# A change to a kernel

A Trainium2 kernel in Tile for eight cores. Each change is traced through the code before it is run; then its result is given, and at the end why.

## The inputs

From the reference program:

~~~python
kernel_name = 'mk_seq_preln_d1_jaxref_r4_a8d051'
~~~

The reference program's inputs, by name, type and shape, before any split over the cores:

~~~text
L0_attn_x: bfloat16 [4, 2048, 256]
L0_attn_ln_g: bfloat16 [256]
L0_attn_ln_b: bfloat16 [256]
L0_attn_h1_w1: bfloat16 [256, 1024]
L0_attn_h1_b1: bfloat16 [1024]
L0_attn_h1_w2: bfloat16 [1024, 256]
L0_attn_h1_b2: bfloat16 [256]
L0_attn_h2_w1: bfloat16 [256, 1024]
L0_attn_h2_b1: bfloat16 [1024]
L0_attn_h2_w2: bfloat16 [1024, 256]
L0_attn_h2_b2: bfloat16 [256]
L0_attn_fm_w1: bfloat16 [256, 1024]
L0_attn_fm_b1: bfloat16 [1024]
L0_attn_fm_w2: bfloat16 [1024, 256]
L0_attn_fm_b2: bfloat16 [256]
L0_ffn_routing_W: bfloat16 [8, 256]
L0_ffn_expert_bias: bfloat16 [8]
L0_ffn_sW1: bfloat16 [256, 128]
L0_ffn_sb1: bfloat16 [128]
L0_ffn_sW2: bfloat16 [128, 256]
L0_ffn_sb2: bfloat16 [256]
L0_ffn_rW1: bfloat16 [8, 256, 128]
L0_ffn_rb1: bfloat16 [8, 128]
L0_ffn_rW2: bfloat16 [8, 128, 256]
L0_ffn_rb2: bfloat16 [8, 256]
~~~

## The kernel

This version passes the check below.

~~~python
import numpy as np
import concourse.tile as tile
from concourse import bass, mybir
from concourse.libnrt import PhysicalAddress, get_dma_mask_from_physical, logical_to_physical_core_id
F32 = mybir.dt.float32
BF16 = mybir.dt.bfloat16
ACTF = mybir.ActivationFunctionType
ALU = mybir.AluOpType
ENG = mybir.EngineType
GROUPS = [list(range(8))]
EPS = 1e-5
NODE = 128
PHYS = [[logical_to_physical_core_id(lg, par, trn_type="TRN2") for lg in range(NODE)] for par in range(2)]
LOGICAL = [{ph: lg for lg, ph in enumerate(m)} for m in PHYS]
def input_shard_spec():
    return {"L0_attn_x": (("core_a", "core_b"), "hbm", None)}
def point_to_point(tc, cc, sem, dst_of, src, target_of, ranks_of):
    for arm in tc.SwitchCoreId([ENG.Pool], n=4 * NODE):
        par = arm.node_id_4 & 1
        lg = LOGICAL[par][arm.pa.phys]
        rank = lg % 8
        phys = lambda r: PHYS[par][lg - rank + r]
        t = target_of(rank)
        if t is not None:
            pa = PhysicalAddress.from_phys(phys(t))
            cc.remote_dma(dst_of(rank), src, remote_sem=sem, pid=pa.pnc, routing_id=arm.pa.rid,
                          dma_engine_mask=get_dma_mask_from_physical(phys(rank), phys(t)))
        else:
            cc.wait_entry_barrier(synchronizes=[src])
        senders = ranks_of(rank)
        if senders:
            inc = sum(bin(get_dma_mask_from_physical(phys(s), phys(rank))).count("1") for s in senders)
            cc.wait_inc(sem, inc, acquire=[dst_of(s) for s in senders])
def kernel(tc, ins, outs):
    nc = tc.nc
    x_d = ins["L0_attn_x"].rearrange("a t d -> (a t) d")
    out_d = outs[0].rearrange("b s d -> (b s) d")
    D, DI, T, NT, C, NC = 256, 1024, 1024, 8, 512, 2
    TPC = C // 128
    g = lambda k: ins["L0_" + k][:]
    with (
        tc.sbuf_pool(name="const", bufs=1) as cp,
        tc.sbuf_pool(name="work", bufs=2) as wp,
        tc.psum_pool(name="psum", bufs=1) as pp,
        tc.manual_schedule(engines={ENG.PE, ENG.Activation}),
    ):
        x_sb = cp.tile([128, NT, D], BF16, name="x_sb")
        def load_x(lo, hi, eng=None):
            (eng or nc.sync).dma_start(out=x_sb[:, lo:hi, :],
                                       in_=x_d[128 * lo : 128 * hi, :].rearrange("(j p) d -> p j d", p=128))
        load_x(0, 2)
        load_x(2, 4)
        rows_a = cp.tile([12, 128], BF16, name="rows_a")
        def load_row(eng, r, k, n):
            eng.dma_start(out=rows_a[r : r + n, :], in_=g(k).rearrange("(n p) -> n p", p=128))
        nc.scalar.preload_act_table_set("gelu_and_others")
        load_row(nc.scalar, 0, "attn_ln_g", 2)
        load_row(nc.scalar, 2, "attn_ln_b", 2)
        load_row(nc.gpsimd, 4, "attn_h2_b1", 8)
        def follow(inst, behind):
            tc.add_manual_dep(inst.ins, behind.ins.name, mybir.DependencyInfo(mybir.DependencyClass.NoSync, mybir.DependencyReason.DATA))
            return inst
        w1, w2 = {}, {}
        def load_w1(nm):
            w1[nm] = cp.tile([128, 2, DI], BF16, name=f"w1_{nm}")
            nc.sync.dma_start(out=w1[nm][:], in_=g(f"attn_{nm}_w1").rearrange("(k p) n -> p k n", p=128))
        def load_w2(nm):
            w2[nm] = cp.tile([128, 8, D], BF16, name=f"w2_{nm}")
            nc.sync.dma_start(out=w2[nm][:], in_=g(f"attn_{nm}_w2").rearrange("(k p) n -> p k n", p=128))
        warm = cp.tile([128, C], BF16, name="warm")
        nc.vector.memset(warm[:], 0.0)
        ident = cp.tile([128, 128], BF16, name="ident")
        nc.gpsimd.memset(ident[:], 1.0)
        nc.gpsimd.affine_select(out=ident[:], in_=ident[:], pattern=[[-1, 128]], compare_op=ALU.is_equal,
                                fill=0.0, base=0, channel_multiplier=1)
        mhalf = cp.tile([128, 8], F32, name="mhalf")
        nc.gpsimd.memset(mhalf[:], -0.5)
        def ps_misc(shape, dt, name):
            return pp.tile(shape, dt, name=name, tag="misc", bufs=2)
        def ps_l1(name):
            return pp.tile([128, C], F32, name=name, tag="l1", bufs=4)
        def ps_acc(name):
            return pp.tile([128, 2, D], F32, name=name, tag="acc", bufs=2)
        wps = ps_misc([128, C], F32, "wps")
        for _ in range(12):
            nc.tensor.matmul(wps[:], lhsT=warm[:, 0:128], rhs=warm[:], start=True, stop=True)
        ca_ps = ps_misc([128, 12], BF16, "ca_ps")
        nc.tensor.transpose(ca_ps[:], rows_a[:], ident[0:12, 0:12])
        ca = cp.tile([128, 12], F32, name="ca")
        nc.vector.tensor_copy(out=ca[:], in_=ca_ps[:])
        load_w1("h2")
        load_x(4, 8)
        def bcast(nm, vec):
            t = cp.tile([128, D], BF16, name=nm)
            nc.sync.dma_start(out=t[:], in_=vec.unsqueeze(0).to_broadcast([128, D]))
            return t
        load_w2("h2")
        g_bc = bcast("g_bc", g("attn_ln_g"))
        b_bc = bcast("b_bc", g("attn_ln_b"))
        h2b2_bc = bcast("h2b2_bc", g("attn_h2_b2"))
        NB = 28
        rows = cp.tile([NB, 128], BF16, name="rows")
        ofs = {}
        r = 0
        for k, n in (("attn_h1_b1", 8), ("attn_h1_b2", 2), ("attn_fm_b1", 8), ("ffn_sb1", 1), ("ffn_rb1", 8)):
            v = g(k)
            if len(v.shape) == 1:
                v = v.rearrange("(n p) -> n p", p=128)
            nc.sync.dma_start(out=rows[r : r + n, :], in_=v)
            ofs[k] = r
            r += n
        NB_USED = r
        rw_rows = cp.tile([8, D], BF16, name="rw_rows")
        nc.sync.dma_start(out=rw_rows[:], in_=g("ffn_routing_W"))
        load_w1("h1")
        load_w2("h1")
        fmb2_bc = bcast("fmb2_bc", g("attn_fm_b2"))
        load_w1("fm")
        load_w2("fm")
        ew1 = cp.tile([128, 2, 9, 128], BF16, name="ew1")
        for k in range(2):
            nc.sync.dma_start(out=ew1[:, k, 0:8, :], in_=g("ffn_rW1")[:, 128 * k : 128 * k + 128, :].rearrange("e p h -> p e h"))
        nc.sync.dma_start(out=ew1[:, :, 8, :], in_=g("ffn_sW1").rearrange("(k p) h -> p k h", p=128))
        ew2 = cp.tile([128, 9, D], BF16, name="ew2")
        nc.sync.dma_start(out=ew2[:, 0:8, :], in_=g("ffn_rW2").rearrange("e p d -> p e d"))
        nc.sync.dma_start(out=ew2[:, 8, :], in_=g("ffn_sW2"))
        eb2 = cp.tile([128, D], BF16, name="eb2")
        dmask = cp.tile([128, 128], BF16, name="dmask")
        ebias = cp.tile([128, 8], BF16, name="ebias")
        nc.sync.dma_start(out=ebias[:], in_=g("ffn_expert_bias").unsqueeze(0).to_broadcast([128, 8]))
        cf_pad = [cp.tile([128, TPC, 128], BF16, name=f"cf_pad{c}") for c in range(NC)]
        S_in = cp.tile([128, 2 * D], BF16, name="S_in")
        PIECES = [(0, 2), (2, 2), (4, 1), (5, 1), (6, 1), (7, 1)]
        every = [cp.tile([128, 7, n * D], BF16, name=f"every{j}") for j, n in PIECES]
        def clear_buffers(behind):
            follow(nc.vector.memset(S_in[:], 0.0), behind)
            for e in every:
                follow(nc.vector.memset(e[:], 0.0), behind)
            for t in cf_pad:
                follow(nc.vector.memset(t[:], 0.0), behind)
                nc.vector.memset(t[:, :, 8:9], 1.0)
        def late_constants(behind):
            follow(nc.gpsimd.memset(dmask[:], 1.0), behind)
            nc.gpsimd.affine_select(out=dmask[:], in_=dmask[:], pattern=[[1, 128]], compare_op=ALU.is_ge,
                                    fill=0.0, base=0, channel_multiplier=-1)
            follow(nc.gpsimd.memset(eb2[:], 0.0), behind)
            nc.sync.dma_start(out=eb2[0:8, :], in_=g("ffn_rb2"))
            nc.sync.dma_start(out=eb2[8:9, :], in_=g("ffn_sb2").unsqueeze(0))
        def mean_var(src, name):
            n = len(src)
            mv = wp.tile([128, n, 2], F32, name="mv_" + name)
            for j, s in enumerate(src):
                st = wp.tile([128, 6], F32, name="st_" + name, bufs=4)
                nc.vector.bn_stats(out=st[:], in_=s)
                nc.vector.bn_aggr(out=mv[:, j, :], in_=st[:])
            return mv
        def stats(src, name):
            n = len(src)
            mv = mean_var(src, name)
            rs = wp.tile([128, n], F32, name="rs_" + name)
            nc.vector.tensor_scalar(out=rs[:], in0=mv[:, :, 1], scalar1=EPS, scalar2=None, op0=ALU.add)
            nc.gpsimd.tensor_tensor(out=rs[:], in0=rs[:], in1=mhalf[:, 0:n], op=ALU.pow)
            return mv, rs
        def norm(out, src, mean, rstd):
            nc.vector.tensor_scalar(out=out, in0=src, scalar1=mean, scalar2=rstd, op0=ALU.subtract, op1=ALU.mult)
        def transpose_cols(dst, src_tiles, lo, affine=False, on_act=()):
            w = 128 * len(src_tiles)
            for k in range(2):
                tp = ps_misc([128, C], BF16, "tp")
                for j, s in enumerate(src_tiles):
                    nc.tensor.transpose(tp[:, 128 * j : 128 * j + 128], s[:, 128 * k : 128 * k + 128], ident[:])
                o = dst[:, k, lo : lo + w]
                if k in on_act:
                    if affine:
                        nc.scalar.activation(out=o, in_=tp[:, 0:w], func=ACTF.Identity, scale=ca[:, k : k + 1], bias=ca[:, 2 + k : 3 + k])
                    else:
                        nc.scalar.copy(out=o, in_=tp[:, 0:w])
                elif affine:
                    nc.vector.tensor_scalar(out=o, in0=tp[:, 0:w], scalar1=ca[:, k : k + 1], scalar2=ca[:, 2 + k : 3 + k],
                                            op0=ALU.mult, op1=ALU.add)
                else:
                    nc.vector.tensor_copy(out=o, in_=tp[:, 0:w])
        cols = cp.tile([128, NB], F32, name="cols")
        def col(k, i):
            if k == "attn_h2_b1":
                return ca[:, 4 + i : 5 + i]
            return cols[:, ofs[k] + i : ofs[k] + i + 1]
        def mlp_l1(nm, rhsT, c, h=None, lo=0, hi=C):
            if h is None:
                h = wp.tile([128, 9, C], BF16, name="h", bufs=3)
            for m in range(8):
                ps = ps_l1("l1")
                for k in range(2):
                    nc.tensor.matmul(ps[:, lo:hi], lhsT=w1[nm][:, k, 128 * m : 128 * m + 128], rhs=rhsT[:, k, c * C + lo : c * C + hi],
                                     start=(k == 0), stop=(k == 1))
                nc.scalar.activation(out=h[:, m, lo:hi], in_=ps[:, lo:hi], func=ACTF.Gelu, bias=col(f"attn_{nm}_b1", m))
            return h
        def l2_pair(h, wt, jj, evac, ks=range(8), pre=None):
            ps = ps_acc("acc")
            for q in range(2):
                i = 2 * jj + q
                first = True
                if pre is not None:
                    pre(ps[:, q, :], i)
                    first = False
                for k in ks:
                    nc.tensor.matmul(ps[:, q, :], lhsT=h[:, k, 128 * i : 128 * i + 128], rhs=wt[:, k, :], start=first, stop=(k == ks[-1]))
                    first = False
            evac(jj, ps)
        def l2_quad(h, wt, evac, ks=range(8)):
            pss = [ps_acc("accq") for _ in range(2)]
            for k in ks:
                for i in range(TPC):
                    nc.tensor.matmul(pss[i // 2][:, i % 2, :], lhsT=h[:, k, 128 * i : 128 * i + 128], rhs=wt[:, k, :],
                                     start=(k == ks[0] and i % 2 == 0), stop=(k == ks[-1]), skip_group_check=True)
            for jj in range(2):
                evac(jj, pss[jj])
        xh = cp.tile([128, NT, D], BF16, name="xh")
        n_tok = cp.tile([128, NT, D], BF16, name="n_tok")
        nT = cp.tile([128, 2, T], BF16, name="nT")
        xhb = cp.tile([128, NT, D], BF16, name="xhb")
        base = cp.tile([128, NT, D], BF16, name="base")
        mvx = cp.tile([128, NT, 2], F32, name="mvx")
        zs = {}
        def first_ln(lo, hi, on_act=()):
            n = hi - lo
            for j in range(lo, hi):
                st = wp.tile([128, 6], F32, name="st_x", bufs=4)
                nc.vector.bn_stats(out=st[:], in_=x_sb[:, j, :])
                nc.vector.bn_aggr(out=mvx[:, j, :], in_=st[:])
            rs = wp.tile([128, n], F32, name="rs_x")
            nc.vector.tensor_scalar(out=rs[:], in0=mvx[:, lo:hi, 1], scalar1=1.0 + EPS, scalar2=EPS * EPS, op0=ALU.mult, op1=ALU.add)
            pw = nc.gpsimd.tensor_tensor(out=rs[:], in0=rs[:], in1=mhalf[:, 0:n], op=ALU.pow)
            for i, j in enumerate(range(lo, hi)):
                z = wp.tile([128, D], BF16, name="z", bufs=8)
                norm(z[:], x_sb[:, j, :], mvx[:, j, 0:1], rs[:, i : i + 1])
                zs[j] = z
            transpose_cols(nT, [zs[j] for j in range(lo, hi)], 128 * lo, True, on_act)
            return pw
        def n_tokens(behind):
            for j in range(NT):
                follow(nc.gpsimd.tensor_tensor(out=n_tok[:, j, :], in0=zs[j][:], in1=g_bc[:], op=ALU.mult), behind)
                nc.gpsimd.tensor_tensor(out=n_tok[:, j, :], in0=n_tok[:, j, :], in1=b_bc[:], op=ALU.add)
        def residuals():
            rs = wp.tile([128, NT], F32, name="rs_xh")
            nc.vector.tensor_scalar(out=rs[:], in0=mvx[:, :, 1], scalar1=EPS, scalar2=None, op0=ALU.add)
            nc.gpsimd.tensor_tensor(out=rs[:], in0=rs[:], in1=mhalf[:, 0:NT], op=ALU.pow)
            for j in range(NT):
                norm(xh[:, j, :], x_sb[:, j, :], mvx[:, j, 0:1], rs[:, j : j + 1])
            for j in range(NT):
                nc.gpsimd.tensor_tensor(out=xhb[:, j, :], in0=xh[:, j, :], in1=b_bc[:], op=ALU.add)
            for j in range(NT):
                nc.gpsimd.tensor_tensor(out=base[:, j, :], in0=x_sb[:, j, :], in1=xh[:, j, :], op=ALU.add)
                nc.gpsimd.tensor_tensor(out=base[:, j, :], in0=base[:, j, :], in1=fmb2_bc[:], op=ALU.add)
        W2t = cp.tile([128, NT, D], BF16, name="W2t", tag="W2t_out")
        W2T = cp.tile([128, 2, T], BF16, name="W2T")
        W1T = cp.tile([128, 2, T], BF16, name="W1T")
        w2_done = []
        def w2_evac(c):
            def f(jj, ps):
                j = TPC * c + 2 * jj
                w2_done.append(nc.vector.tensor_tensor(out=W2t[:, j : j + 2, :], in0=ps[:], in1=h2b2_bc[:].unsqueeze(1).to_broadcast([128, 2, D]), op=ALU.add))
            return f
        def state(c):
            ps = ps_acc("acc_s")
            for k in range(2):
                for i in range(TPC):
                    j = TPC * c + i
                    nc.tensor.matmul(ps[:, k, :], lhsT=W2t[:, j, 128 * k : 128 * k + 128], rhs=n_tok[:, j, :],
                                     start=(i == 0), stop=(i == TPC - 1))
            return ps
        def w1_l2(h, c):
            pss = [ps_acc("acc_w1") for _ in range(2)]
            for k in range(8):
                for m in range(2):
                    nc.tensor.matmul(pss[m][:].rearrange("p a b -> p (a b)"), lhsT=w2["h1"][:, k, 128 * m : 128 * m + 128], rhs=h[:, k, 0:C],
                                     start=(k == 0), stop=(k == 7))
            for m in range(2):
                o, p = W1T[:, m, c * C : (c + 1) * C], pss[m][:].rearrange("p a b -> p (a b)")
                if m == 0:
                    nc.scalar.activation(out=o, in_=p, func=ACTF.Identity, bias=col("attn_h1_b2", m))
                else:
                    nc.vector.tensor_scalar(out=o, in0=p, scalar1=col("attn_h1_b2", m), scalar2=None, op0=ALU.add)
        gt = cp.tile([128, NT, D], BF16, name="gt")
        uT = cp.tile([128, 2, T], BF16, name="uT")
        Sp = [cp.tile([128, 2, D], BF16, name=f"Sp{c}") for c in range(NC)]
        def attn_scores(c):
            W3 = []
            for i in range(TPC):
                j = TPC * c + i
                w = C - 128 * i
                ps = ps_l1("l1_w3")
                for k in range(2):
                    nc.tensor.matmul(ps[:, 0:w], lhsT=W2T[:, k, 128 * j : 128 * j + 128], rhs=W1T[:, k, 128 * j : 128 * j + w],
                                     start=(k == 0), stop=(k == 1))
                t = wp.tile([128, C], BF16, name="W3s", bufs=8)
                nc.vector.tensor_tensor(out=t[:, 0:128], in0=ps[:, 0:128], in1=dmask[:], op=ALU.mult)
                if w > 128:
                    nc.scalar.copy(out=t[:, 128:w], in_=ps[:, 128:w])
                W3.append(t)
            return W3
        def attn_out(c, W3):
            for jj in range(TPC // 2):
                ps = ps_acc("acc_t")
                for q in range(2):
                    i = 2 * jj + q
                    j = TPC * c + i
                    for k in range(2):
                        nc.tensor.matmul(ps[:, q, :], lhsT=W1T[:, k, 128 * j : 128 * j + 128], rhs=Sp[c][:, k, :], start=(k == 0), stop=False)
                    for s in range(i + 1):
                        nc.tensor.matmul(ps[:, q, :], lhsT=W3[s][:, 128 * (i - s) : 128 * (i - s) + 128], rhs=n_tok[:, TPC * c + s, :],
                                         start=False, stop=(s == i))
                nc.scalar.activation(out=gt[:, TPC * c + 2 * jj : TPC * c + 2 * jj + 2, :], in_=ps[:], func=ACTF.Gelu)
        us = {}
        def chain1(c, jj):
            j = TPC * c + 2 * jj
            mv, rs = stats([gt[:, j + i, :] for i in range(2)], "t")
            x1 = wp.tile([128, 2, D], BF16, name="x1", bufs=4)
            for i in range(2):
                norm(x1[:, i, :], gt[:, j + i, :], mv[:, i, 0:1], rs[:, i : i + 1])
            nc.vector.tensor_tensor(out=x1[:], in0=x1[:], in1=g_bc[:].unsqueeze(1).to_broadcast([128, 2, D]), op=ALU.mult)
            nc.vector.tensor_tensor(out=x1[:], in0=x1[:], in1=xhb[:, j : j + 2, :], op=ALU.add)
            mv, rs = stats([x1[:, i, :] for i in range(2)], "x1")
            for i in range(2):
                u = wp.tile([128, D], BF16, name="u", bufs=8)
                norm(u[:], x1[:, i, :], mv[:, i, 0:1], rs[:, i : i + 1])
                us[j + i] = u
        x2 = cp.tile([128, NT, D], BF16, name="x2")
        xnT = cp.tile([128, 2, T], BF16, name="xnT")
        xs = {}
        def x2_evac(c):
            def f(jj, ps):
                j = TPC * c + 2 * jj
                nc.vector.tensor_tensor(out=x2[:, j : j + 2, :], in0=ps[:], in1=base[:, j : j + 2, :], op=ALU.add)
                mv, rs = stats([x2[:, j + i, :] for i in range(2)], "x2")
                for i in range(2):
                    t = wp.tile([128, D], BF16, name="xn", bufs=8)
                    norm(t[:], x2[:, j + i, :], mv[:, i, 0:1], rs[:, i : i + 1])
                    xs[j + i] = t
            return f
        rwT = cp.tile([128, 2, 8], BF16, name="rwT")
        def router(c):
            lp = ps_misc([128, TPC, 8], F32, "lp")
            for i in range(TPC):
                j = TPC * c + i
                for k in range(2):
                    nc.tensor.matmul(lp[:, i, :], lhsT=xnT[:, k, 128 * j : 128 * j + 128], rhs=rwT[:, k, :], start=(k == 0), stop=(k == 1))
            lg = wp.tile([128, TPC, 8], F32, name="lg")
            nc.vector.tensor_tensor(out=lg[:], in0=lp[:], in1=ebias[:].unsqueeze(1).to_broadcast([128, TPC, 8]), op=ALU.add)
            sp = wp.tile([128, TPC, 8], F32, name="sp")
            rl = wp.tile([128, TPC, 8], F32, name="rl")
            nc.vector.tensor_scalar(out=rl[:], in0=lg[:], scalar1=0.0, scalar2=None, op0=ALU.max)
            nc.vector.scalar_tensor_tensor(out=sp[:], in0=rl[:], scalar=-2.0, in1=lg[:], op0=ALU.mult, op1=ALU.add)
            nc.scalar.activation(out=sp[:], in_=sp[:], func=ACTF.Exp)
            nc.scalar.activation(out=sp[:], in_=sp[:], func=ACTF.Ln, bias=1.0)
            nc.vector.tensor_tensor(out=sp[:], in0=sp[:], in1=rl[:], op=ALU.add)
            nc.vector.tensor_scalar(out=sp[:], in0=sp[:], scalar1=2.0 ** -64, scalar2=None, op0=ALU.max)
            nc.scalar.activation(out=sp[:], in_=sp[:], func=ACTF.Ln)
            act = wp.tile([128, TPC, 8], F32, name="act")
            nc.scalar.activation(out=act[:], in_=sp[:], func=ACTF.Exp, scale=0.5)
            m8 = wp.tile([128, TPC, 8], F32, name="m8")
            rep = wp.tile([128, TPC, 8], F32, name="rep")
            for i in range(TPC):
                nc.vector.max(out=m8[:, i, :], in_=lg[:, i, :])
            nc.vector.memset(m8[:, :, 2:8], -3.0e38)
            for i in range(TPC):
                nc.vector.match_replace(out=rep[:, i, :], in_to_replace=m8[:, i, :], in_values=lg[:, i, :], imm_value=-3.2e38)
            nc.vector.tensor_tensor(out=rep[:], in0=rep[:], in1=lg[:], op=ALU.not_equal)
            cfp = cf_pad[c][:].rearrange("p i (q e) -> p i q e", q=4)[:, :, :, 0:8]
            nc.vector.tensor_tensor(out=cfp, in0=act[:].unsqueeze(2).to_broadcast([128, TPC, 4, 8]),
                                    in1=rep[:].unsqueeze(2).to_broadcast([128, TPC, 4, 8]), op=ALU.mult)
        def router_T(c):
            cp_ps = ps_misc([128, C], BF16, "cp_ps")
            for i in range(TPC):
                nc.tensor.transpose(cp_ps[:, 128 * i : 128 * i + 128], cf_pad[c][:, i, :], ident[:])
            cfT = wp.tile([128, C], BF16, name="cfT")
            nc.vector.tensor_copy(out=cfT[:], in_=cp_ps[:])
            return cfT
        EXPERTS = [8] + list(range(8))
        def moe_l1(c, es, silus):
            for e in es:
                ps = ps_l1("l1_e")
                for k in range(2):
                    nc.tensor.matmul(ps[:], lhsT=ew1[:, k, e, :], rhs=xnT[:, k, c * C : (c + 1) * C], start=(k == 0), stop=(k == 1))
                b = col("ffn_sb1", 0) if e == 8 else col("ffn_rb1", e)
                nc.scalar.activation(out=silus[:, e, :], in_=ps[:], func=ACTF.Silu, bias=b)
        def moe_scale(es, silus, cfT):
            for e in es:
                if e == 8:
                    continue
                bc = wp.tile([128, C], BF16, name="bc", bufs=3)
                nc.vector.stream_shuffle(out=bc[:].bitcast(F32), in_=cfT[:].bitcast(F32), mask=[e] * 32)
                nc.vector.tensor_tensor(out=silus[:, e, :], in0=silus[:, e, :], in1=bc[:], op=ALU.mult)
        out_sb = cp.tile([128, NT, D], BF16, name="out_sb", tag="W2t_out")
        out_v = out_d.rearrange("(r j p) d -> p r j d", r=8, p=128)
        def gather(cc, piece):
            j, n = PIECES[piece]
            point_to_point(tc, cc, cc.sems[1 + piece], lambda r: every[piece][:, r - 1, :],
                           out_sb[:, j : j + n, :].rearrange("p a b -> p (a b)"),
                           lambda r: 0 if r else None, lambda r: range(1, 8) if r == 0 else ())
            for q in range(n):
                nc.sync.dma_start(out=out_v[:, 0, j + q, :], in_=out_sb[:, j + q, :])
                nc.sync.dma_start(out=out_v[:, 1:8, j + q, :], in_=every[piece][:, :, q * D : (q + 1) * D])
        def moe_out(j, n, ps):
            nc.vector.tensor_tensor(out=out_sb[:, j : j + n, :], in0=ps, in1=x2[:, j : j + n, :], op=ALU.add)
        first_ln(0, 2, (1,))
        h2 = [mlp_l1("h2", nT, 0, lo=0, hi=256)]
        first_ln(2, 4, (1,))
        mlp_l1("h2", nT, 0, h=h2[0], lo=256, hi=512)
        last_pow = first_ln(4, 8, (1,))
        n_tokens(last_pow)
        late_constants(last_pow)
        h2.append(mlp_l1("h2", nT, 1))
        cols_ps = ps_misc([128, NB], BF16, "cols_ps")
        nc.tensor.transpose(cols_ps[:, 0:NB_USED], rows[0:NB_USED, :], ident[0:NB_USED, 0:NB_USED])
        nc.vector.tensor_copy(out=cols[:, 0:NB_USED], in_=cols_ps[:, 0:NB_USED])
        rwT_ps = ps_misc([128, 2, 8], BF16, "rwT_ps")
        for k in range(2):
            nc.tensor.transpose(rwT_ps[:, k, :], rw_rows[:, 128 * k : 128 * k + 128], ident[0:8, 0:8])
        nc.vector.tensor_copy(out=rwT[:], in_=rwT_ps[:])
        for jj in range(2):
            l2_pair(h2[0], w2["h2"], jj, w2_evac(0))
        h1 = [mlp_l1("h1", nT, 0)]
        for jj in range(2):
            l2_pair(h2[1], w2["h2"], jj, w2_evac(1))
        clear_buffers(w2_done[1])
        transpose_cols(W2T, [W2t[:, j, :] for j in range(0, TPC)], 0, on_act=(0, 1))
        S0 = cp.tile([128, 2, D], F32, name="S0")
        S_tot = cp.tile([128, 2 * D], BF16, name="S_tot")
        ps0 = state(0)
        nc.vector.tensor_copy(out=S0[:], in_=ps0[:])
        ps1 = state(1)
        nc.vector.tensor_tensor(out=S_tot[:], in0=ps1[:].rearrange("p a b -> p (a b)"), in1=S0[:].rearrange("p a b -> p (a b)"), op=ALU.add)
        with tc.collective(replica_groups=GROUPS, shared_outs=[S_in[:]] + [e[:] for e in every], sems=1 + len(PIECES)) as cc:
            point_to_point(tc, cc, cc.sems[0], lambda r: S_in[:], S_tot[:],
                           lambda r: r + 1 if r % 2 == 0 else None, lambda r: (r - 1,) if r % 2 else ())
            w1_l2(h1[0], 0)
            residuals()
            transpose_cols(W2T, [W2t[:, j, :] for j in range(TPC, NT)], C, on_act=(0, 1))
            W3a = attn_scores(0)
            nc.vector.tensor_copy(out=Sp[0][:].rearrange("p a b -> p (a b)"), in_=S_in[:])
            nc.vector.tensor_tensor(out=Sp[1][:], in0=S_in[:].rearrange("p (a b) -> p a b", a=2), in1=S0[:], op=ALU.add)
            attn_out(0, W3a)
            h1.append(mlp_l1("h1", nT, 1))
            w1_l2(h1[1], 1)
            W3b = attn_scores(1)
            attn_out(1, W3b)
            for jj in range(2):
                chain1(0, jj)
            transpose_cols(uT, [us[j] for j in range(0, TPC)], 0, True, on_act=(1,))
            hf = [mlp_l1("fm", uT, 0)]
            chain1(1, 0)
            chain1(1, 1)
            l2_quad(hf[0], w2["fm"], x2_evac(0))
            hf.append(None)
            for jj in range(2):
                lo = 256 * jj
                transpose_cols(uT, [us[TPC + 2 * jj + i] for i in range(2)], C + lo, True, on_act=(1,))
                hf[1] = mlp_l1("fm", uT, 1, h=hf[1], lo=lo, hi=lo + 256)
            nc.scalar.preload_act_table_set("natural_log_exp_and_others")
            l2_pair(hf[1], w2["fm"], 0, x2_evac(1))
            transpose_cols(xnT, [xs[j] for j in range(0, TPC)], 0, on_act=(1,))
            router(0)
            l2_pair(hf[1], w2["fm"], 1, x2_evac(1))
            hs = [wp.tile([128, 9, C], BF16, name="h", bufs=3) for _ in range(NC)]
            moe_l1(0, EXPERTS[:3], hs[0])
            cfT = [router_T(0)]
            moe_scale(EXPERTS[:3], hs[0], cfT[0])
            for e in EXPERTS[3:]:
                moe_l1(0, [e], hs[0])
                moe_scale([e], hs[0], cfT[0])
            def bias(c):
                return lambda ps, i: nc.tensor.matmul(ps, lhsT=cfT[c][:, 128 * i : 128 * i + 128], rhs=eb2[:], start=True, stop=False)
            def evac_out(c):
                return lambda jj, ps: moe_out(TPC * c + 2 * jj, 2, ps[:])
            l2_pair(hs[0], ew2, 0, evac_out(0), ks=EXPERTS, pre=bias(0))
            transpose_cols(xnT, [xs[j] for j in range(TPC, NT)], C, on_act=(1,))
            nc.scalar.preload_act_table_set("natural_log_exp_and_others")
            router(1)
            gather(cc, 0)
            l2_pair(hs[0], ew2, 1, evac_out(0), ks=EXPERTS, pre=bias(0))
            moe_l1(1, EXPERTS[:3], hs[1])
            cfT.append(router_T(1))
            moe_scale(EXPERTS[:3], hs[1], cfT[1])
            for e in EXPERTS[3:]:
                moe_l1(1, [e], hs[1])
                moe_scale([e], hs[1], cfT[1])
            gather(cc, 1)
            for i in range(TPC):
                ps = ps_acc("acc_f")
                bias(1)(ps[:, 0, :], i)
                for e in EXPERTS:
                    nc.tensor.matmul(ps[:, 0, :], lhsT=hs[1][:, e, 128 * i : 128 * i + 128], rhs=ew2[:, e, :], start=False, stop=(e == EXPERTS[-1]))
                moe_out(TPC + i, 1, ps[:, 0:1, :])
                gather(cc, 2 + i)
~~~

## The check

Each version is built for the chip and then run in the instruction-level simulator with its race detector on. The run must end, and the outputs must be finite and agree with the reference within bounds. A version can fail by a data race, a semaphore race, a deadlock, NaN or inf, wrong values, a read of memory that it has not written, or a refusal by the build. The simulator fills memory that was never written with NaN and refuses most reads of bytes that still belong to an earlier tile. Tile gives a tile its slot at its first write; tiles of one tag take their slots in the order in which the code first writes them, while other ready work may be reordered; a deadlock over slots is found when the kernel is built.

## Change 1, to the kernel above

~~~diff
--- before.py
+++ after.py
@@ -82,12 +82,11 @@
         def ps_acc(name):
             return pp.tile([128, 2, D], F32, name=name, tag="acc", bufs=2)
         wps = ps_misc([128, C], F32, "wps")
-        for _ in range(12):
+        for _ in range(11):
             nc.tensor.matmul(wps[:], lhsT=warm[:, 0:128], rhs=warm[:], start=True, stop=True)
         ca_ps = ps_misc([128, 12], BF16, "ca_ps")
         nc.tensor.transpose(ca_ps[:], rows_a[:], ident[0:12, 0:12])
         ca = cp.tile([128, 12], F32, name="ca")
-        nc.vector.tensor_copy(out=ca[:], in_=ca_ps[:])
         load_w1("h2")
         load_x(4, 8)
         def bcast(nm, vec):
@@ -134,8 +133,6 @@
         every = [cp.tile([128, 7, n * D], BF16, name=f"every{j}") for j, n in PIECES]
         def clear_buffers(behind):
             follow(nc.vector.memset(S_in[:], 0.0), behind)
-            for e in every:
-                follow(nc.vector.memset(e[:], 0.0), behind)
             for t in cf_pad:
                 follow(nc.vector.memset(t[:], 0.0), behind)
                 nc.vector.memset(t[:, :, 8:9], 1.0)
@@ -222,21 +219,23 @@
         base = cp.tile([128, NT, D], BF16, name="base")
         mvx = cp.tile([128, NT, 2], F32, name="mvx")
         zs = {}
-        def first_ln(lo, hi, on_act=()):
+        rsx = {}
+        def first_stats(lo, hi):
             n = hi - lo
             for j in range(lo, hi):
                 st = wp.tile([128, 6], F32, name="st_x", bufs=4)
                 nc.vector.bn_stats(out=st[:], in_=x_sb[:, j, :])
                 nc.vector.bn_aggr(out=mvx[:, j, :], in_=st[:])
-            rs = wp.tile([128, n], F32, name="rs_x")
+            rs = wp.tile([128, n], F32, name=f"rs_first{lo}", bufs=1)
             nc.vector.tensor_scalar(out=rs[:], in0=mvx[:, lo:hi, 1], scalar1=1.0 + EPS, scalar2=EPS * EPS, op0=ALU.mult, op1=ALU.add)
-            pw = nc.gpsimd.tensor_tensor(out=rs[:], in0=rs[:], in1=mhalf[:, 0:n], op=ALU.pow)
+            rsx[lo] = rs
+            return nc.gpsimd.tensor_tensor(out=rs[:], in0=rs[:], in1=mhalf[:, 0:n], op=ALU.pow)
+        def first_norm(lo, hi, on_act=()):
             for i, j in enumerate(range(lo, hi)):
                 z = wp.tile([128, D], BF16, name="z", bufs=8)
-                norm(z[:], x_sb[:, j, :], mvx[:, j, 0:1], rs[:, i : i + 1])
+                norm(z[:], x_sb[:, j, :], mvx[:, j, 0:1], rsx[lo][:, i : i + 1])
                 zs[j] = z
             transpose_cols(nT, [zs[j] for j in range(lo, hi)], 128 * lo, True, on_act)
-            return pw
         def n_tokens(behind):
             for j in range(NT):
                 follow(nc.gpsimd.tensor_tensor(out=n_tok[:, j, :], in0=zs[j][:], in1=g_bc[:], op=ALU.mult), behind)
@@ -403,11 +402,16 @@
                 nc.sync.dma_start(out=out_v[:, 1:8, j + q, :], in_=every[piece][:, :, q * D : (q + 1) * D])
         def moe_out(j, n, ps):
             nc.vector.tensor_tensor(out=out_sb[:, j : j + n, :], in0=ps, in1=x2[:, j : j + n, :], op=ALU.add)
-        first_ln(0, 2, (1,))
-        h2 = [mlp_l1("h2", nT, 0, lo=0, hi=256)]
-        first_ln(2, 4, (1,))
-        mlp_l1("h2", nT, 0, h=h2[0], lo=256, hi=512)
-        last_pow = first_ln(4, 8, (1,))
+        with tc.manual_schedule(engines={ENG.DVE, ENG.Pool}):
+            first_stats(0, 2)
+            first_stats(2, 4)
+            nc.vector.tensor_copy(out=ca[:], in_=ca_ps[:])
+            first_norm(0, 2, (1,))
+            h2 = [mlp_l1("h2", nT, 0, lo=0, hi=256)]
+            first_norm(2, 4, (1,))
+            mlp_l1("h2", nT, 0, h=h2[0], lo=256, hi=512)
+            last_pow = first_stats(4, 8)
+            first_norm(4, 8, (1,))
         n_tokens(last_pow)
         late_constants(last_pow)
         h2.append(mlp_l1("h2", nT, 1))
@@ -424,19 +428,19 @@
         for jj in range(2):
             l2_pair(h2[1], w2["h2"], jj, w2_evac(1))
         clear_buffers(w2_done[1])
-        transpose_cols(W2T, [W2t[:, j, :] for j in range(0, TPC)], 0, on_act=(0, 1))
         S0 = cp.tile([128, 2, D], F32, name="S0")
         S_tot = cp.tile([128, 2 * D], BF16, name="S_tot")
         ps0 = state(0)
         nc.vector.tensor_copy(out=S0[:], in_=ps0[:])
+        transpose_cols(W2T, [W2t[:, j, :] for j in range(0, TPC)], 0, on_act=(0, 1))
         ps1 = state(1)
         nc.vector.tensor_tensor(out=S_tot[:], in0=ps1[:].rearrange("p a b -> p (a b)"), in1=S0[:].rearrange("p a b -> p (a b)"), op=ALU.add)
         with tc.collective(replica_groups=GROUPS, shared_outs=[S_in[:]] + [e[:] for e in every], sems=1 + len(PIECES)) as cc:
             point_to_point(tc, cc, cc.sems[0], lambda r: S_in[:], S_tot[:],
                            lambda r: r + 1 if r % 2 == 0 else None, lambda r: (r - 1,) if r % 2 else ())
+            transpose_cols(W2T, [W2t[:, j, :] for j in range(TPC, NT)], C, on_act=(0, 1))
             w1_l2(h1[0], 0)
             residuals()
-            transpose_cols(W2T, [W2t[:, j, :] for j in range(TPC, NT)], C, on_act=(0, 1))
             W3a = attn_scores(0)
             nc.vector.tensor_copy(out=Sp[0][:].rearrange("p a b -> p (a b)"), in_=S_in[:])
             nc.vector.tensor_tensor(out=Sp[1][:], in0=S_in[:].rearrange("p (a b) -> p a b", a=2), in1=S0[:], op=ALU.add)
~~~

### Trace

1. The hunks, in order.
   - Warm-up matmuls into `wps` go from 12 to 11. The copy `ca_ps` → `ca` leaves this spot (tag `misc`, 2 PSUM slots).
   - `clear_buffers` loses the memset of all six `every` tiles. `S_in` and `cf_pad` keep theirs.
   - `first_ln` splits into `first_stats` and `first_norm`. `rs_x` (bufs 2) becomes `rs_first0`, `rs_first2` and `rs_first4` (bufs 1), held in `rsx`.
   - The calls move under an inner `tc.manual_schedule(engines={ENG.DVE, ENG.Pool})`, with the `ca` copy after two stats calls.
   - The first W2T transposes move behind `state(0)`. The second move ahead of `w1_l2(h1[0], 0)` and `residuals()`.

2. Warm-up. Does any reader depend on the count? `wps` is never read, and every matmul has `start=True, stop=True`, so 11 leaves nothing open. This closes.

3. The late `ca` copy. Could a reader of `ca` be traced before its write? The copy is traced after `first_stats(2, 4)` and before `first_norm(0, 2, (1,))`, so each reader gets a true dependency on it.

4. Slots of `misc`. The order of first writes is `wps` (slot 0), `ca_ps` (slot 1), `tp` k=0 (slot 0), `tp` k=1 (slot 1). The second `tp` needs the `ca` copy finished. On DVE that copy precedes the norms, and it waits only for the `ca_ps` transpose, which precedes the `tp` transposes on PE. It needs no `tp`. For k=0, DVE evacuates after PE's transposes, which need z tiles already made. No cycle exists for (0,2). For (2,4) and (4,8) the preceding `tp` pair was evacuated by DVE (k=0) and ACT (k=1) earlier in their own orders. This closes.

5. DVE and Pool in written order. DVE runs bn_stats/bn_aggr for tiles 0 and 1, `rs_first0`, the same for 2 and 3, the `ca` copy, norms 0 and 1, an evacuation, norms 2 and 3, an evacuation, stats 4 to 7, norms 4 to 7, and an evacuation. Pool runs three `pow` calls, each waiting for its own `rs` add. Could norm 0 wait on something behind it? It needs the first `pow`, which needs only `rs_first0` and `mhalf`, and both come earlier. The last trip needs `load_x(4, 8)`, issued on sync with no dependence on DVE. `st_x` has 4 buffers and its eight tiles are each consumed by the next `bn_aggr`, so the fifth reuses a finished slot. This is clear.

6. `rsx` names. `first_norm(0,2)`, `(2,4)` and `(4,8)` read keys 0, 2 and 4, set by the three stats calls. Widths 2, 2 and 4 match `rs[:, i : i + 1]`. Each tag has one tile, so none is overwritten. `z` has bufs=8 and exactly eight tiles. The two-input `pow` stays on Pool with SBUF operands only. Growth is three tiny tiles for two.

7. `last_pow` now precedes `first_norm(4, 8)`. `follow(..., last_pow)` orders the Pool work of `n_tokens` and `late_constants` behind it. Multiplications for j=4 to 7 still read `zs[j]`, whose norms are traced before `n_tokens`. No wait is lost.

8. Moved W2T transposes. The first reader of W2T is `attn_scores(0)`, with blocks j=0 to 3. Blocks 4 to 7 are read in `attn_scores(1)`. Both writes still precede them. `state(0)` reads `W2t` and `n_tok`, not W2T. It takes an `acc` slot, while the transposes take `misc`, so two different tags are involved. The `acc` tiles of the h2 pairs are evacuated by `w2_evac`, `ps0` by the S0 copy and `ps1` by the `S_tot` add, so `state(1)` and `w1_l2` get slots. ACT evacuates both k with plain copies that depend on no later instruction. This holds.

9. The removed memset: who writes `every` before its first read? The readers are in `gather`, outside the core switch: `nc.sync.dma_start(out=out_v[:, 1:8, j + q, :], in_=every[piece][:, :, q * D : (q + 1) * D])`. Every core runs these lines.
   The writers are remote DMAs with destination `every[piece][:, r - 1, :]` and target `lambda r: 0 if r else None`.
   - Rank 0: ranks 1 to 7 fill slices 0 to 6, and `cc.wait_inc(sem, inc, acquire=...)` covers all seven before the output DMA. All 7 × n × 256 columns are written.
   - Rank 1: its target is 0 and its senders are `()`. Nothing arrives in its own `every`, and it has no `wait_inc`.
   - Rank 7: the same.

10. Do other lines initialise it on ranks 1 to 7? `shared_outs=[S_in[:]] + [e[:] for e in every]` names the tiles but shows no data write. `clear_buffers` was the only local writer, and now it writes `S_in` and `cf_pad` alone. Each `every` has its own name in a bufs=1 pool, so no earlier tile's data supplies bytes. On those seven cores piece 0 reads [128, 7, 512] that nothing wrote. The simulator holds NaN there, and the DMA copies it to `out_v[:, 1:8, ...]`. Pieces 1 to 5 repeat this.

11. Could it be harmless because only rank 0 has the complete answer? The other ranks' rows 1 to 7 were zeros before, so a comparison of them with the whole reference cannot have been in force. Still, the check names a read of unwritten memory as a failure, and that read occurs on all seven ranks on any schedule. `S_in` on even ranks has the same pattern, but its memset stays. How the shared outputs are treated at collective entry is not printed.

12. Forecast. The reordering of DVE, Pool and transposes closes through the traced dependencies and slot orders. The removed `every` memset leaves ranks 1 to 7 sending never-written SBUF to the output, on every schedule. The expected first failure is that read; NaN in their outputs would be its consequence. The remaining doubt is whether the shared-output declaration, or a check confined to rank 0, makes the read pass.

Verdict before the run: it reads memory that it has not written, or goes out of bounds (chance of passing: 32 in 100).

### Result

The version read memory that it had not written, or went out of bounds.

~~~text
concourse.bass_interp.WorkerFailure: Worker process crashed during simulation: 2 (exit code 1), 3 (exit code 1), 4 (exit code 1), 5 (exit code 1), 6 (exit code 1), 7 (exit code 1), 8 (exit code 1)
Worker 2 raised RuntimeError: Attempt to read data for sbuf tensor every0_178 (id: 32) accessed memory that's uninitialized
(The other workers' errors are in this exception's `raised`, and on stderr.)
~~~

## Trying a fix

Steps 9 and 10 found this fault. `every0` is piece 0's tile; if worker n is rank n - 1, workers 2 to 8 are the seven ranks that receive nothing into `every`. Restoring the deleted local writer supplies defined bytes before the output DMA.

~~~diff
--- before.py
+++ after.py
@@ -134,4 +134,6 @@
         def clear_buffers(behind):
             follow(nc.vector.memset(S_in[:], 0.0), behind)
+            for e in every:
+                follow(nc.vector.memset(e[:], 0.0), behind)
             for t in cf_pad:
                 follow(nc.vector.memset(t[:], 0.0), behind)
~~~

The loop writes all six `every` tiles on every core, so pieces 1 to 5 are mended with piece 0. It stands before the collective that lists them in `shared_outs`, as in the passing version, and adds no space. The build succeeded and the run reached the output DMA. What remains is a race or wrong value that the crash hid, in the reordered DVE and Pool work or the moved transposes; their dependencies close in the trace, so this weighs little. Chance of passing: 91 in 100.

The patched version passed the check.

The pass confirms that defined bytes in `every` cure the read, and that no race or wrong value lay behind it; the patched version was not run on a chip. Zeros again reach output rows 1 to 7 of the seven other ranks. It gives up the memset removal and keeps the reordering, whose hunks no run tested alone. Another place for a repair is the `every` output DMA after the switch, if those rows need no data; the check wants finite outputs, and this was not tried.

## Why change 1 failed

The rule is in the check's own text: a version can fail by a read of memory that it has not written. Before the change, the memset loop in `clear_buffers` protected the output DMA on the ranks that no sender targets.

On a chip the read would not stop; ranks 1 to 7 would store stale SBUF in output rows that held zeros before. Whether anything uses those rows is not printed, and that was not run.

The trace in hindsight. The forecast was right, and steps 9 and 10 decided it. Step 12's doubt, whether the `shared_outs` declaration or a check confined to rank 0 would let the read pass, is settled: neither did. The chance of 32 left more doubt than steps 9 and 10 supported. Step 10 went too far in one point: in the run the DMA did not copy NaN to the output, because the simulator refused the read itself, as step 12 expected. Step 11 left the treatment of shared outputs at collective entry open as not printed; the finding did not need it. The reordering that steps 3 to 8 closed also stands in the patched version, which passed the check.

To carry over. When a change deletes the memset of a buffer that remote DMAs fill, check for every rank that each byte it reads from the buffer is written first. Look at the ranks that no sender targets, and at any part of the buffer that no sender fills; code after the core switch runs on all ranks.
